# A change to a kernel

A Trainium2 kernel in raw Bass. Each change is traced through the code before it is run; then its result is given, and at the end why.

## The inputs

From the reference program:

~~~python
kernel_name = 'mk_flamingo_gated_d2_seqx_r4_d0dbe0'
~~~

The reference program's inputs, by name, type and shape:

~~~text
x: float32 [4, 512, 512]
ctx_512: float32 [4, 512, 128]
g_xattn: float32 [2]
g_ffn: float32 [2]
L0_ffn_w_gate: float32 [512, 8]
L0_ffn_w_gate_up: float32 [8, 512, 512]
L0_ffn_w_down: float32 [8, 256, 512]
L0_ffn_w_sh_gate_up: float32 [512, 2048]
L0_ffn_w_sh_down: float32 [1024, 512]
L1_ffn_gate_w: float32 [512, 32]
L1_ffn_wg: float32 [32, 512, 192]
L1_ffn_wu: float32 [32, 512, 192]
L1_ffn_wd: float32 [32, 192, 512]
L1_ffn_sg: float32 [512, 384]
L1_ffn_su: float32 [512, 384]
L1_ffn_sd: float32 [384, 512]
~~~

## The kernel

This version passes the check below. Parts that the changes do not touch are left out, as marked.

~~~python
from contextlib import ExitStack
import concourse.bass as bass
from concourse import mybir
ALU = mybir.AluOpType
ACT = mybir.ActivationFunctionType
AX = mybir.AxisListType
F32 = mybir.dt.float32
F32R = mybir.dt.float32r
I32 = mybir.dt.int32
P = 128
B, S, H = 4, 512, 512
TOK = B * S
TT = TOK // P
TPB = S // P
QH, KVH = 32, 8
D = H // QH
G = QH // KVH
KVD = KVH * D
EPS = 1e-5
UNITS = B * KVH
RING = 8
LAG_MAX, LAG_NEG, LAG_EXP, LAG_OUT = 1, 2, 3, 4
SLOTS = TPB * G
PAIR = 2 * D
# ... lines 25 to 32 stand in the diff
        order += [("max", 2 * d), ("max", 2 * d + 1)]
        order += [("turn", 0)] * (d == TURN_AT) + [("q", 0)] * (d == TURN_Q_AT and k % 2)
    return [(k, *entry) for entry in order]
RING_ORDER = [entry for k in range(KVH) for entry in ring_order(k)]
RING_BANK = {entry: i % 3 for i, entry in enumerate(RING_ORDER)}
def make_attention(nc, layer, t):
    x = t["x"]
    with ExitStack() as ctx:
        def sb(name, shape, dt=F32):
            return ctx.enter_context(nc.sbuf_tensor(f"{name}_{layer}", shape, dt))
        def sem(name):
            return t["sem"]("attn_" + name)
        score_ps = ctx.enter_context(nc.psum_tensor(f"score_ps_{layer}", [P, 2, 2, S], F32))
        ring_ps = ctx.enter_context(nc.psum_tensor(f"ring_ps_{layer}", [P, 3, S], F32))
        out_ps = ctx.enter_context(nc.psum_tensor(f"out_ps_{layer}", [P, S], F32))
        xh = sb("xh", [P, TPB, 2, KVH, PAIR])
        ctx_tok = sb("ctx_tok", [P, TT, KVD])
        ctx_T = sb("ctx_T", [P, 2, TOK])
        k_hi, k_lo = sb("k_hi", [P, 2, TOK], F32R), sb("k_lo", [P, 2, TOK], F32R)
        v_ones = sb("v_ones", [P, RING, TPB, 32])
        stats, mean_var, rstd, minus_half = t["stats"], t["mean_var"], t["rstd"], t["minus_half"]
        gate_raw = sb("gate_raw", [P, 2])
        gate = t["gates"]
        q_raw = sb("q_raw", [P, 2, S])
        q_hi, q_lo = sb("q_hi", [P, 2, 2, S], F32R), sb("q_lo", [P, 2, 2, S], F32R)
        no_max = sb("no_max", [P // 4, 2, S])
        q_turned = sb("q_turned", [P, RING, 2, S], F32R)
        k_turned = sb("k_turned", [P, RING, S], F32R)
        maxima = sb("maxima", [P, 2, SLOTS])
        max_parts = sb("max_parts", [P, 2, 2 * SLOTS], F32R)
        max_rows = sb("max_rows", [2 * SLOTS, 2, P], F32R)
# ... lines 64 to 70 stand in the diff
        x_first, x_loaded = [sem(f"x_first_{c}") for c in range(TPB)], [sem(f"x_loaded_{b}") for b in range(B)]
        ln_stats, ln_var, ln_rstd, ln_done = sem("ln_stats"), sem("ln_var"), sem("ln_rstd"), sem("ln_done")
        gate_ready, pool_set, filled = sem("gate_ready"), sem("pool_set"), sem("filled")
        k_hi_made, k_lo_made, v_gated, v_ready = sem("k_hi_made"), sem("k_lo_made"), sem("v_gated"), sem("v_ready")
        q_turns, q_copied, q_hi_made, q_split = sem("q_turns"), sem("q_copied"), sem("q_hi_made"), sem("q_split")
        second_q = sem("second_q")
        placed = [sem("placed_even"), sem("placed_odd")]
        max_scored, max_taken = sem("max_scored"), sem("max_taken")
        max_hi, max_split, max_turned, max_copied = sem("max_hi"), sem("max_split"), sem("max_turned"), sem("max_copied")
# ... lines 80 to 85 stand in the diff
                for k in range(KVH):
                    step(b, k)
            for k in range(LAG_OUT):
                step(B, k)
        def stage(b, k, lag):
            if isinstance(b, int) and not 0 <= b * KVH + k - lag < UNITS:
                return None
            return b * KVH + (k - lag)
        def batch_head(b, k, lag):
            return b + (k - lag) // KVH, (k - lag) % KVH
        def past(b, k, n):
            return not isinstance(b, int) or b * KVH + k >= n
        def turn_of(b, k):
            if k % 2 == 0 or b * KVH + k + 3 >= UNITS:
                return None
            return b * (KVH // 2) + (k + 3) // 2
        def max_place(b, k, i):
            lag, n = LAG_MAX - (i + AHEAD) // SLOTS, (i + AHEAD) % SLOTS
            return lag, n, stage(b, k, lag)
        def ring(k, what, i=0):
            return ring_ps[:, RING_BANK[k, what, i], :]
        block = ctx.enter_context(nc.Block())
        @block.sync
        def _(sp):
            def load_ctx_T(b):
                sp.dma_start(ctx_T[:, :, b * S:(b + 1) * S], t["ctx_T"][:, :, b * S:(b + 1) * S]).then_inc(ctx_T_loaded[b], 16)
            def load_x(b):
                sp.dma_start(x[:, b * TPB:(b + 1) * TPB, :],
                             t["x_rows"][b * S:(b + 1) * S, :].rearrange("(n p) d -> p n d", p=P)).then_inc(x_loaded[b], 16)
            for c in range(TPB):
                sp.dma_start(x[:, c, :], t["x_rows"][c * P:(c + 1) * P, :]).then_inc(x_first[c], 16)
            load_ctx_T(0)
            sp.dma_start(ctx_tok[:], t["ctx"].rearrange("b (n p) d -> p (b n) d", p=P)).then_inc(ctx_loaded, 16)
            def place(b, k):
                if stage(b, k, 0) is None:
                    return
                sp.wait_ge(k_lo_made, 2 * b + 2)
                sp.nop(nofuse=True)
                if past(b, k, RING):
                    sp.wait_ge(scored, b * (2 * TPB * KVH) + 2 * TPB * (k - RING + 1))
                    sp.nop(nofuse=True)
                if past(b, k, 2):
                    sp.wait_ge(placed[k % 2], b * (16 * PLACES * KVH // 2) + 16 * PLACES * (k // 2))
                    sp.nop(nofuse=True)
                half, rows = k // 4, slice((k % 4) * PAIR, (k % 4 + 1) * PAIR)
                for part, src in ((0, k_hi), (1, k_lo), (2, k_hi)):
                    sp.dma_start(k_turned[part:P:4, k, :].bitcast(F32), src[rows, half, bass.ds(b * S, S)].bitcast(F32)
# ... lines 133 to 135 left out
                sp.nop(nofuse=True)
                if (b, k) == (0, 0):
                    sp.wait_ge(second_q, 2)
                sp.nop(nofuse=True)
                for part, src in ((0, q_hi), (1, q_hi), (2, q_lo)):
                    sp.dma_start(q_turned[part:P:4, k, :, :].bitcast(F32), src[rows, half, :, :].bitcast(F32)
                                 ).then_inc(placed[k % 2], 16)
            def place_max(b, k):
                if (u := stage(b, k, LAG_NEG)) is None:
                    return
                par, slot = (k - LAG_NEG) % 2, (k - LAG_NEG) % RING
                sp.wait_ge(max_copied, u + 1)
                for part in range(2):
                    sp.dma_start(q_turned[3 + 4 * part:P:64, slot, :, :].bitcast(F32),
                                 max_rows[part * SLOTS:(part + 1) * SLOTS, par, :].bitcast(F32)).then_inc(max_placed[par], 16)
# ... lines 151 to 159 left out
        def _(pool):
# ... lines 161 to 165 left out
            pool.memset(v_ones[:, :, :, D:D + 1], 1.0).then_inc(pool_set, 1)
            pool.memset(pick[:], 0.0).then_inc(picked, 1)
            pool.wait_ge(picked, 1)
            pool.affine_select(out=pick[:], in_=pick[:], compare_op=ALU.not_equal, fill=1.0, base=0,
                               pattern=[[-P // G, G], [-1, USED]], channel_multiplier=1).then_inc(picked, 1)
# ... lines 171 to 173 left out
                pool.wait_ge(ln_var, n + b + 1)
                pool.tensor_tensor(out=rstd[:, tiles], in0=mean_var[:, tiles, 1], in1=minus_half[:, tiles], op=ALU.pow
                                   ).then_inc(ln_rstd, 1)
            def put_v(b, k):
                if (u := stage(b, k, LAG_MAX)) is None:
                    return
                bb, g = batch_head(b, k, LAG_MAX)
                if past(b, k, LAG_MAX + RING):
                    pool.wait_ge(pv_done, TPB * u + (TPB - TPB * RING))
                    pool.nop(nofuse=True)
                pool.tensor_copy(v_ones[:, (k - LAG_MAX) % RING, :, 0:D], ctx_tok[:, bass.ds(bb * TPB, TPB), g * D:(g + 1) * D]
                                 ).then_inc(v_ready, 1)
            def split_max(b, k):
                if (u := stage(b, k, LAG_NEG)) is None:
                    return
                par = (k - LAG_NEG) % 2
                pool.wait_ge(max_taken, SLOTS * u + SLOTS)
                if past(b, k, LAG_NEG + 2):
                    pool.wait_ge(max_turned, u + (-1))
                pool.nop(nofuse=True)
                pool.tensor_copy(max_parts[:, par, 0:SLOTS], maxima[:, par, :]).then_inc(max_hi, 1)
                pool.wait_ge(max_hi, u + 1)
                pool.nop(nofuse=True)
                pool.tensor_tensor(out=max_parts[:, par, SLOTS:2 * SLOTS], in0=maxima[:, par, :],
                                   in1=max_parts[:, par, 0:SLOTS].bitcast(F32), op=ALU.subtract).then_inc(max_split, 1)
            def split_q(b, k):
                if (turn := turn_of(b, k)) is None:
                    return
                pair, half = (k + 3) // 2 % 2, (k + 3) // 4 % 2
                pool.wait_ge(q_copied, turn + 1)
                if past(b, k, 5):
                    for par in range(2):
                        pool.wait_ge(placed[par], b * (16 * PLACES * KVH // 2) + 32 * PLACES * ((k + 3) // 4 - 1))
                        pool.nop(nofuse=True)
                pool.nop(nofuse=True)
                pool.tensor_copy(q_hi[:, half, pair, :], q_raw[:, pair, :]).then_inc(q_hi_made, 1)
                pool.wait_ge(q_hi_made, max(1, turn))
                pool.nop(nofuse=True)
                pool.tensor_tensor(out=q_lo[:, half, pair, :], in0=q_raw[:, pair, :], in1=q_hi[:, half, pair, :].bitcast(F32),
                                   op=ALU.subtract).then_inc(q_split, 1)
            def add_x(b, k):
                if (u := stage(b, k, LAG_OUT)) is None:
# ... lines 216 to 222 stand in the diff
            root(0)
            split_q(-1, 5)
            pool.wait_ge(ctx_loaded, 16)
            pool.wait_ge(gate_ready, 1)
            pool.tensor_scalar(ctx_tok[:], ctx_tok[:], gate[:, 0:1], None, ALU.mult).then_inc(v_gated, 1)
            def step(b, k):
                if k == 3 and b < B - 1:
                    root(b + 1)
                split_max(b, k)
                if isinstance(b, int) and b == 0 and k == LAG_MAX:
                    pool.wait_ge(v_gated, 1)
                put_v(b, k)
                split_q(b, k)
                add_x(b, k)
                if isinstance(b, int) and b == B and k >= 1:
                    root(k - 1, B)
            steps(step)
        @block.tensor
        def _(pe):
            ident, ident_r = t["ident"], t["ident_r"]
            def ring_bank_free(b, k, what, i=0):
                at = RING_ORDER.index((k, what, i))
                for back in range(1, len(RING_ORDER)):
                    k0, what, i = RING_ORDER[at - back]
                    if RING_BANK[k0, what, i] != RING_BANK[RING_ORDER[at]]:
                        continue
                    b0, k0 = (b, k0) if back <= at else (b, k0 - KVH)
                    if isinstance(b0, int) and b0 * KVH + k0 < -KVH:
                        return
                    if what == "max":
                        _, n, u = max_place(b0, k0, i)
                        if u is not None:
                            return pe.wait_ge(max_taken, SLOTS * u + n + 1)
                    elif what == "turn":
                        if (u := stage(b0, k0, LAG_OUT)) is not None:
                            pe.wait_ge(out_read, u + 1)
                        if (u := stage(b0, k0, LAG_NEG)) is not None:
                            pe.wait_ge(max_copied, u + 1)
                        if u is not None or stage(b0, k0, LAG_OUT) is not None:
                            return
                    elif -3 <= b0 * KVH + k0 < UNITS - 3:
                        return pe.wait_ge(q_copied, b0 * (KVH // 2) + (k0 + 3) // 2 + 1)
            def turn_q(b, k):
                if (turn := turn_of(b, k)) is None:
# ... lines 267 to 270 left out
                for c in range(TPB):
                    mm = pe.transpose(ring(k, "q")[:, c * P:(c + 1) * P],
                                      xh[:, c, pair, first:first + 4, :].rearrange("p u e -> p (u e)"), ident[:])
                mm.then_inc(q_turns, 1)
            def turn_max(b, k):
                if (u := stage(b, k, LAG_NEG)) is None:
                    return
                pe.wait_ge(max_split, u + 1)
                ring_bank_free(b, k, "turn")
                pe.transpose(ring(k, "turn")[0:2 * SLOTS, SLOTS * USED:SLOTS * USED + P].bitcast(F32R),
                             max_parts[:, (k - LAG_NEG) % 2, :], ident_r[:]).then_inc(max_turned, 1)
            def turn_out(b, k):
                if (u := stage(b, k, LAG_OUT)) is None:
                    return
                pe.wait_ge(out_copied, u + 1)
                if stage(b, k, LAG_NEG) is None:
                    ring_bank_free(b, k, "turn")
                if isinstance(b, int) and u == 0:
                    pe.wait_ge(picked, 2)
                for c in range(TPB):
                    mm = pe.matmul(ring(k, "turn")[:, c * G * USED:(c + 1) * G * USED], out_rows[:, c * P:(c + 1) * P],
                                   pick[:].rearrange("p h e -> p (h e)"), start=True, stop=True)
                mm.then_inc(out_turned, 1)
            def head_rows(a):
                return slice(64 * a, 64 * a + 64)
            def score_for_max(b, k, i):
                lag, n, u = max_place(b, k, i)
                if u is None:
                    return
                slot, par = (k - lag) % RING, (k - lag) % 2
                c, h = n // G, n % G
                if n == 0:
                    pe.wait_ge(placed[par], 16 * PLACES * ((u + 2 - par) // 2) if isinstance(u, int) else
                               b * (16 * PLACES * KVH // 2) + 16 * PLACES * ((k - lag) // 2 + 1))
                ring_bank_free(b, k, "max", i)
                rows = head_rows(h % 2)
                pe.matmul(ring(k, "max", i), q_turned[rows, slot, h // 2, c * P:(c + 1) * P],
                          k_turned[rows, slot, :], start=True, stop=True).then_inc(max_scored, 1)
            def score_for_exp(b, k, c, pair, a):
                lag, c = (LAG_EXP, c) if c < TPB else (LAG_EXP - 1, 0)
                if (u := stage(b, k, lag)) is None:
                    return
                slot, par = (k - lag) % RING, (k - lag) % 2
                n = 2 * c + pair
                if n == 0 and a == 1:
                    pe.wait_ge(max_placed[par], 16 * u + (32 if par == 0 else 16))
                if a == 1 and (past(b, k, lag + 1) or n >= 2):
                    pe.wait_ge(exped, 2 * TPB * u + (n - 1))
                rows = head_rows(a)
                mm = pe.matmul(score_ps[:, pair, a, :], k_turned[rows, slot, c * P:(c + 1) * P],
                               q_turned[rows, slot, pair, :], start=True, stop=True)
                if a == 0:
                    mm.then_inc(scored, 1)
            def probs_times_v(b, k, c):
                if (u := stage(b, k, LAG_EXP)) is None:
                    return
                if c == 0:
                    pe.wait_ge(v_ready, u + 1)
                    if past(b, k, LAG_EXP + 1):
                        pe.wait_ge(out_copied, u + 0)
                pe.wait_ge(exped, 2 * TPB * u + 2 * c + 2)
                for h in range(G):
                    mm = pe.matmul(out_ps[32 * h:32 * h + 32, :], v_ones[:, (k - LAG_EXP) % RING, c, :],
                                   probs[:, c % 2, h // 2, h % 2, :], start=(c == 0), stop=(c == TPB - 1))
                mm.then_inc(pv_done, 1)
            turn_q(-1, 5)
            turn_q(-1, 7)
            def step(b, k):
                for d in range(SLOTS // 2):
                    c, pair = d // 2, d % 2
                    score_for_max(b, k, 2 * d)
                    score_for_exp(b, k, c + 1, pair, 1)
                    score_for_exp(b, k, c + 1, pair, 0)
                    score_for_max(b, k, 2 * d + 1)
                    if pair == 1:
                        probs_times_v(b, k, c)
                    if d == TURN_AT:
                        turn_max(b, k)
                        turn_out(b, k)
                    if d == TURN_Q_AT:
                        turn_q(b, k)
            steps(step)
        @block.scalar
        def _(act):
            for i, g in enumerate((t["g_xattn"], t["g_ffn"])):
                act.dma_start(gate_raw[:, i:i + 1], g[layer:layer + 1].rearrange("(a n) -> a n", a=1).to_broadcast([P, 1])
                              ).then_inc(gate_loaded, 16)
            act.wait_ge(gate_loaded, 32)
            act.activation(gate[:], gate_raw[:], ACT.Tanh).then_inc(gate_ready, 1)
            def round_k(b):
                act.wait_ge(ctx_T_loaded[b], 16)
                act.activation(k_hi[:, :, b * S:(b + 1) * S], ctx_T[:, :, b * S:(b + 1) * S], ACT.Copy).then_inc(k_hi_made, 1)
            def copy_q(b, k):
                if (turn := turn_of(b, k)) is None:
                    return
                act.wait_ge(q_turns, turn + 1)
                if turn == 3:
                    act.wait_ge(second_q, 2)
# ... lines 369 to 374 stand in the diff
                act.wait_ge(scored, 2 * TPB * u + 2 * c + pair + 1)
                if past(b, k, LAG_EXP + 1) or c >= 2:
                    act.wait_ge(pv_done, TPB * u + (c - 1))
                act.activation(probs[:, c % 2, pair, :, :], score_ps[:, pair, :, :], ACT.Exp,
                               scale=float(D) ** -0.5).then_inc(exped, 1)
            def copy_out(b, k):
                if (u := stage(b, k, LAG_OUT)) is None:
                    return
                act.wait_ge(pv_done, TPB * u + TPB)
                if past(b, k, LAG_OUT + 1):
                    act.wait_ge(out_turned, u + 0)
                act.activation(out_rows[:], out_ps[:], ACT.Copy).then_inc(out_copied, 1)
            def step(b, k):
                if b == 0 and k in (2, 4, 6):
                    round_k(k // 2)
                for n in range(2 * TPB):
# ... lines 391 to 396 stand in the diff
            copy_q(-1, 5)
            copy_q(-1, 7)
            steps(step)
        @block.vector
        def _(dve):
            def moments_of_tile(b, c):
                i = b * TPB + c
                dve.bn_stats(stats[:, i, :], x[:, i, :]).then_inc(ln_stats, 1)
            def moments_of_batch(b, n=0):
                dve.wait_ge(ln_stats, 2 * TPB * (n + b) + TPB)
                for i in range(b * TPB, (b + 1) * TPB):
                    dve.bn_aggr(mean_var[:, i, :], stats[:, i, :]).then_inc(ln_stats, 1)
                dve.wait_ge(ln_stats, 2 * TPB * (n + b) + 2 * TPB)
                var = mean_var[:, b * TPB:(b + 1) * TPB, 1]
                dve.tensor_scalar(var, var, EPS, None, ALU.add).then_inc(ln_var, 1)
            def normalize(b, c):
                tile = slice(b * TPB + c, b * TPB + c + 1) if isinstance(b, int) else bass.ds(b * TPB + c, 1)
                dve.tensor_scalar(xh[:, c, :, :, :].rearrange("p a u e -> p u a e"),
                                  x[:, tile, :].rearrange("p t (u a e) -> p (t u) a e", u=KVH, a=2),
                                  mean_var[:, tile, 0:1].rearrange("p a o -> p (a o)"), rstd[:, tile],
                                  ALU.subtract, ALU.mult).then_inc(ln_done, 1)
            def next_batch(b, k, n):
                c, rest = divmod(n, 4)
                if b + 1 >= B or rest:
                    return
                if k == 2:
                    if c == 0:
                        dve.wait_ge(x_loaded[b + 1], 16)
                    moments_of_tile(b + 1, c)
                elif k == 3 and c == 0:
                    moments_of_batch(b + 1)
                elif k == 3 and c < TPB - 1:
                    split_k(b + 1, c - 1)
                elif k == KVH // 2:
                    if c == 0:
                        dve.wait_ge(ln_rstd, b + 2)
                        dve.wait_ge(q_turns, b * (KVH // 2) + KVH // 2)
                    normalize(b + 1, c)
            def split_k(b, half):
                dve.wait_ge(k_hi_made, b + 1)
                cols = slice(b * S, (b + 1) * S)
                dve.tensor_tensor(k_lo[:, half, cols], ctx_T[:, half, cols], k_hi[:, half, cols].bitcast(F32), ALU.subtract
                                  ).then_inc(k_lo_made, 1)
            def split_second_q():
                dve.wait_ge(q_copied, 2)
                dve.tensor_copy(q_hi[:, 0, 1, :], q_raw[:, 1, :]).then_inc(second_q, 1)
                dve.wait_ge(second_q, 1)
                dve.tensor_tensor(q_lo[:, 0, 1, :], q_raw[:, 1, :], q_hi[:, 0, 1, :].bitcast(F32), ALU.subtract).then_inc(second_q, 1)
            for c in range(TPB):
                dve.wait_ge(x_first[c], 16)
                moments_of_tile(0, c)
            moments_of_batch(0)
            dve.wait_ge(ln_rstd, 1)
            for c in range(TPB):
                normalize(0, c)
            for half in range(2):
                split_k(0, half)
            split_second_q()
            def take_max(b, k, i):
                lag, n, u = max_place(b, k, i)
                if u is None:
                    return
                par, c, h = (k - lag) % 2, n // G, n % G
                if n == 0 and past(b, k, lag + 2):
                    dve.wait_ge(max_split, u + (-1))
# ... lines 462 to 489 stand in the diff
                    for c in range(TPB):
                        moments_of_tile(k - 1, c)
# ... lines 492 to 500 stand in the diff
SCHED = P + 8
PRODUCTS = ((0, 0), (0, 1), (1, 0))
SOFT_SEMS = ("gathered_a", "gathered_b", "accumulated_a", "accumulated_b")
def make_ffn(nc, layer, t):
    x, gate = t["x"], t["gates"][:, 1:2]
    E, F, FS, K = t["E"], t["F"], t["FS"], t["K"]
    HC = H // P
    FC = FS // P
    FK = 2
    FW = F // FK
    NBK = 2
    ROWS = TOK + P
    PAIRS = TT * K
    HOTS = min(4, 2 * HC * F // 512)
    EVERY, DOWN = (4 * HC, 0) if layer == 0 else (3, TPB * FC)
    GU = 6 * HC * FC // EVERY
    TABLE_BANK = 4
    def hots_by(g, done, down=0):
        return (g - 1) * (GU + DOWN) + done // EVERY + down
    with ExitStack() as ctx:
        def sb(name, shape, dt=F32):
            return ctx.enter_context(nc.sbuf_tensor(f"{name}_f{layer}", shape, dt))
        def sem(name):
            return t["sem"]("ffn_" + name)
        def soft_sem(name):
            return t["soft_sems"][layer][name]
        def dram(name, shape, dt=F32):
            return nc.dram_tensor(f"{name}_f{layer}", shape, dt, kind="Internal").ap()
        bank = ctx.enter_context(nc.psum_tensor(f"bank_f{layer}", [P, 8, 512], F32))
        xh_rows = dram("xh_rows", (ROWS, H))
        acc_rows = t["out"] if layer == 1 else dram("acc_rows", (ROWS, H))
        sched_dram = dram("sched_dram", (P, 3), I32)
        stats, mean_var, rstd, minus_half = t["stats"], t["mean_var"], t["rstd"], t["minus_half"]
        with ExitStack() as first_use:
            xh = first_use.enter_context(nc.sbuf_tensor(f"xh_f{layer}", [P, 2, TPB, H], F32))
        x_parts = sb("x_parts", [P, 2, HC, S], F32R)
        w_router = sb("w_router", [P, HC, E])
        logits_T = sb("logits_T", [E, S])
        logits = sb("logits", [P, TT, E])
        with ExitStack() as first_use:
            first_use.enter_context(nc.sbuf_tensor(f"w_gu_even_f{layer}", [P, HC, 2 * F], F32))
            slot_hot = first_use.enter_context(nc.sbuf_tensor(f"slot_hot_f{layer}", [P, HOTS, P], F32R))
# ... lines 543 to 562 left out
        ones_e, before, before_n = sb("ones_e", [P, E]), sb("before", [P, E]), sb("before_n", [P, E])
# ... lines 564 to 584 left out
        ln_stats, ln_var, ln_rstd, ln_done = sem("ln_stats"), sem("ln_var"), sem("ln_rstd"), sem("ln_done")
        weights_in, spare_stored, const_set = (sem(n) for n in ("weights_in", "spare_stored", "const_set"))
        router_in = sem("router_in")
        xh_stored = [sem("xh_stored_even"), sem("xh_stored_odd")]
        xt_turned, xt_copied, lT_done, lT_copied, l_turned, logits_in = (sem(n) for n in
            ("xt_turned", "xt_copied", "lT_done", "lT_copied", "l_turned", "logits_in"))
        shifted, activated, chain = sem("shifted"), sem("activated"), sem("chain")
        mask_ready, ranked, ranks_read, y0_added = sem("mask_ready"), sem("ranked"), sem("ranks_read"), sem("y0_added")
        sched_ready, sched_out, sched_in = sem("sched_ready"), sem("sched_out"), sem("sched_in")
        places_ready, slot_hot_made, tile_hot_made, hot_used = (sem(n) for n in
            ("places_ready", "slot_hot_made", "tile_hot_made", "hot_used"))
        table_ready = sem("table_ready")
        gu_done, silu_done, h_done, y_done, y_read = (sem(n) for n in ("gu_done", "silu_done", "h_done", "y_done", "y_read"))
        acc_set, expert_w = sem("acc_set"), sem("expert_w")
        in_cols, gathered, xg_turned, xg_copied = sem("in_cols"), [soft_sem("gathered_a"), soft_sem("gathered_b")], sem("xg_turned"), sem("xg_copied")
        egu_done, esilu_done, eh_done, eh_turned, eh_copied, ey_done, ey_copied = (sem(n) for n in
            ("egu_done", "esilu_done", "eh_done", "eh_turned", "eh_copied", "ey_done", "ey_copied"))
        gu_hi_done, gu_split, dn_hi_done, dn_split, xg_hi, eh_hi = (sem(n) for n in
            ("gu_hi_done", "gu_split", "dn_hi_done", "dn_split", "xg_hi", "eh_hi"))
        sx_hi, sx_split, sw_hi, sw_split = sem("sx_hi"), sem("sx_split"), sem("sw_hi"), sem("sw_split")
        gate_done = sem("gate_done")
        out_cols = sem("out_cols")
# ... lines 607 to 612 left out
        def _(sp):
# ... lines 614 to 625 left out
            def load_expert(e, half):
                for piece in range(2):
                    if not isinstance(e, int):
                        sp.wait_ge(gu_split, 2 * e + (piece - 3))
                        sp.nop(nofuse=True)
                    rows, n = slice(piece * HC // 2, (piece + 1) * HC // 2), HC * F
                    sp.dma_start(w_gu[:, half, rows, :].rearrange("p c f -> p (c f)"),
                                 t["w_gu"](e)[:, :, piece * n:(piece + 1) * n].rearrange("a p n -> p (a n)")).then_inc(expert_w, 16)
                    sp.wait_ge(expert_w, 48 * e + (16 * piece + 16))
                    sp.nop(nofuse=True)
                if not isinstance(e, int):
                    sp.wait_ge(dn_split, e - 1)
                    sp.nop(nofuse=True)
# ... lines 639 to 656 left out
            with sp.Fori(1, E // 2) as pair:
                for half in range(2):
                    e = pair * 2 + half
                    sp.wait_ge(expert_w, 48 * e)
                    sp.nop(nofuse=True)
# ... lines 662 to 664 left out
            sp.nop(nofuse=True)
            sp.wait_ge(accumulated[1], turns * 16)
            sp.nop(nofuse=True)
        @block.gpsimd
        def _(pool):
# ... lines 670 to 698 left out
            for f in range(FC):
                pool.wait_ge(silu_done, f + 1)
                pool.tensor_tensor(out=h_T[:, f, :], in0=silu_T[:, f % NBK, :], in1=h_T[:, f, :], op=ALU.mult
# ... lines 702 to 722 left out
            def gather(i, half):
                pool.wait_ge(in_cols, i + 1)
                pool.nop(nofuse=True)
# ... lines 726 to 731 left out
            def scatter(i, half, others):
                pool.wait_ge(out_cols, i + 1)
                pool.wait_ge(ey_copied, i + 1)
                if others is not None:
                    pool.wait_ge(accumulated[1 - half], others)
                    pool.nop(nofuse=True)
                pool.indirect_dma_start(acc_rows, bass.IndirectOffsetOnAxis(ap=idx_out[:, half:half + 1], axis=0),
                                        y_tok[:, half, :], None, compute_op=ALU.add).then_inc(accumulated[half], 16)
            def step(i, half, others=None):
                if others is None:
# ... lines 742 to 756 left out
            with pool.Fori(2, turns) as turn:
                step(turn * 2 + 1, 1)
                step(turn * 2 + 2, 0)
# ... lines 760 to 765 left out
        def _(pe):
# ... lines 767 to 785 left out
            def turn_logits(b):
# ... lines 787 to 789 left out
                pe.nop(nofuse=True)
# ... lines 791 to 874 left out
            def gate_up(i, half, e):
# ... lines 876 to 879 left out
                n, par = 0, pe.snap(e % 2)
                for d in range(HC):
                    for x_part, w_part in PRODUCTS:
                        mm = pe.matmul(bank[:, half, 0:2 * F], xg_T[:, half, x_part, d, :],
                                       w_gu_parts[:, bass.ds(par, 1), w_part, d, :].rearrange("p a f -> p (a f)"),
# ... lines 885 to 894 left out
            def down(i, half, e, before=None):
                pe.wait_ge(eh_copied, i + 1)
                if before is not None:
# ... lines 898 to 901 left out
                n, par = 0, pe.snap(e % 2)
                for f in range(FK):
                    for h_part, w_part in PRODUCTS:
                        mm = pe.matmul(bank[:, 2 + half, :], hg_T[:, half, h_part, f, :],
                                       w_dn_parts[:, bass.ds(par, 1), w_part, f, :].rearrange("p a f -> p (a f)"),
# ... lines 907 to 945 left out
        def _(act):
            def copy_batch(b):
                for c in range(TPB):
                    act.wait_ge(xt_turned, TPB * b + c + 1)
                    act.activation(xT[:, :, bass.ds(b * S + c * P, P)], bank[:, c % 2, :].rearrange("p (d m) -> p d m", d=HC),
                                   ACT.Copy).then_inc(xt_copied, 1)
            def copy_logits_T(b):
# ... lines 953 to 955 left out
                act.activation(logits_T[:], bank[0:E, 2, :], ACT.Copy).then_inc(lT_copied, 1)
            def copy_logits(b):
                act.wait_ge(l_turned, b + 1)
                act.activation(logits[:, b * TPB:(b + 1) * TPB, :].rearrange("p t e -> p (t e)"),
                               bank[:, 3, 0:TPB * E], ACT.Copy).then_inc(logits_in, 1)
# ... lines 961 to 976 left out
            def shared_x_hi(g):
                act.wait_ge(gu_done, g * FC)
                act.activation(x_parts[:, 0, :, :], xT[:, :, g * S:(g + 1) * S], ACT.Copy).then_inc(sx_hi, 1)
            def shared_w_hi(n):
                f = n % FC
                for o, w in ((0, w_sh_gate), (1, w_sh_up)):
                    act.wait_ge(gate_done if o == 0 else gu_done, n)
                    act.activation(w_sh_parts[:, o, 0, :, :], w[:, :, f * P:(f + 1) * P], ACT.Copy).then_inc(sw_hi, 1)
            def shared_silu(g, f):
# ... lines 986 to 989 left out
                if g == 0:
                    act.activation(h_T[:, f, :], bank[:, 2 * (n % NBK) + 1, :], ACT.Copy)
# ... lines 992 to 998 left out
            for c in range(TPB):
                act.wait_ge(y_done, c + 1)
                act.activation(y0(c), bank[:, 6 + c % 2, :], ACT.Copy, scale=gate[:, 0:1]).then_inc(y_read, 1)
# ... lines 1002 to 1011 left out
            def gu_hi(e, piece):
                act.wait_ge(expert_w, 48 * e + (16 * piece + 16))
                par = e % 2 if isinstance(e, int) else act.snap(e % 2)
                rows = slice(piece * HC // 2, (piece + 1) * HC // 2)
                act.activation(w_gu_parts[:, bass.ds(par, 1), 0, rows, :].rearrange("p a d f -> p (a d f)"),
                               w_gu[:, bass.ds(par, 1), rows, :].rearrange("p a d f -> p (a d f)"), ACT.Copy
                               ).then_inc(gu_hi_done, 1)
            def dn_hi(e):
                act.wait_ge(expert_w, 48 * e + 48)
                par = e % 2 if isinstance(e, int) else act.snap(e % 2)
                act.activation(w_dn_parts[:, bass.ds(par, 1), 0, :, :].rearrange("p a f h -> p (a f h)"),
                               w_dn[:, bass.ds(par, 1), :, :].rearrange("p a f h -> p (a f h)"), ACT.Copy).then_inc(dn_hi_done, 1)
            def x_hi(i, half):
# ... lines 1025 to 1027 left out
                act.activation(xg_T[:, half, 0, :, :].rearrange("p d m -> p (d m)"), bank[:, 6, :], ACT.Copy).then_inc(xg_hi, 1)
            def h_hi(i, half, before=None):
                act.wait_ge(eh_turned, i + 1)
                if before is not None:
# ... lines 1032 to 1034 left out
                act.activation(hg_T[:, half, 0, :, :].rearrange("p f m -> p (f m)"), bank[0:FW, 7, 0:FK * P], ACT.Copy
# ... lines 1036 to 1041 left out
            def y_out(i, half, before=None):
                act.wait_ge(ey_done, i + 1)
                if before is not None:
# ... lines 1045 to 1048 left out
                act.activation(idx_out[:, half:half + 1], row, ACT.Copy).then_inc(out_cols, 1)
                act.activation(y_tok[:, half, :], bank[:, 2 + half, :], ACT.Copy, scale=weight).then_inc(ey_copied, 1)
# ... lines 1051 to 1086 left out
            with act.Fori(1, turns) as turn:
                step(turn * 2 + 1, 1)
                step(turn * 2 + 2, 0)
# ... lines 1090 to 1094 left out
        def _(dve):
            def normalize(i):
# ... lines 1097 to 1101 left out
                dve.tensor_scalar(xh[:, (i // TPB) % 2, i % TPB, :], x[:, i, :], mean_var[:, i, 0:1], rstd[:, i:i + 1],
                                  ALU.subtract, ALU.mult).then_inc(ln_done, 1)
# ... lines 1104 to 1116 left out
            def then(ins, signal=None, value=None):
                if signal is not None:
# ... lines 1119 to 1124 left out
            def over_e(a):
                return a[:, :, None].to_broadcast([P, TT, E])
            dve.wait_ge(const_set, CONSTS)
            if layer == 0:
# ... lines 1129 to 1133 left out
                then(dve.reciprocal(stat2[:], stat1[:]))
                then(dve.tensor_tensor(prob[:], prob[:], over_e(stat2), ALU.mult))
# ... lines 1136 to 1140 left out
            kth = top[:, :, K - 1:K].to_broadcast([P, TT, E])
# ... lines 1142 to 1144 left out
            then(dve.tensor_scalar(stat1[:], stat1[:], -1.0, float(K), ALU.mult, ALU.add))
            flat = "p t e -> p (t e)"
            then(dve.tensor_tensor_scan(tmp[:].rearrange(flat), reset_e[:].rearrange(flat), tied[:].rearrange(flat), 0.0,
                                        ALU.mult, ALU.add))
            then(dve.tensor_tensor(tmp[:], tmp[:], over_e(stat1), ALU.is_le))
            then(dve.tensor_tensor(tied[:], tied[:], tmp[:], ALU.mult))
# ... lines 1151 to 1154 left out
            then(dve.reciprocal(stat2[:], stat1[:]))
            then(dve.tensor_scalar(stat2[:], stat2[:], gate[:, 0:1], None, ALU.mult))
            then(dve.tensor_tensor(weight[:], prob[:], over_e(stat2), ALU.mult))
# ... lines 1158 to 1160 left out
            then(dve.tensor_tensor_scan(cum_t[:].rearrange(flat_t), reset_t[:].rearrange(flat_t), total_t[:].rearrange(flat_t),
                                        0.0, ALU.mult, ALU.add))
# ... lines 1163 to 1168 left out
            then(dve.tensor_tensor_scan(ends_f[:], ones_e[:], tiles_f[:], 0.0, ALU.mult, ALU.add))
            then(dve.tensor_tensor(expert_base[:], ends_f[:], tiles_f[:], ALU.subtract))
            then(dve.tensor_scalar(expert_base[:], expert_base[:], float(P), 1.0, ALU.mult, ALU.add))
            then(dve.tensor_tensor(row1[:], above[:], expert_base[:, None, :].to_broadcast([P, TT, E]), ALU.add))
            then(dve.tensor_tensor(row1[:], row1[:], mask[:], ALU.mult))
# ... lines 1174 to 1181 left out
            then(dve.tensor_copy(entry[:, :, :, 0], token_f[:, :, None].to_broadcast([P, TT, K])))
            def weights_of(k):
                then(dve.tensor_tensor(tmp[:], row1[:], top_rows[:, :, k:k + 1].to_broadcast([P, TT, E]), ALU.is_equal))
                then(dve.tensor_tensor(tmp[:], tmp[:], weight[:], ALU.mult))
# ... lines 1186 to 1188 left out
            def over_t(a):
                return a[:, :, None].to_broadcast([P, E, TT])
            first_to, last_from = before, before_n
            def experts_ended():
                then(dve.tensor_copy(ends_i[:], ends_f[:]))
                then(dve.tensor_scalar(before[:], ends_f[:], tile_f[:, 0:1], None, ALU.is_le))
                then(dve.tensor_tensor(before_n[:], before[:], tiles_f[:], ALU.mult))
                then(dve.tensor_reduce(ncol[:, 0:1], before[:], AX.X, ALU.add))
                then(dve.tensor_reduce(ncol[:, 1:2], before_n[:], AX.X, ALU.add))
            def next_expert():
                then(dve.tensor_scalar(next_e[:], ncol[:, 0:1], 1.0, None, ALU.add))
                then(dve.tensor_scalar(has_next[:], next_e[:], float(E), None, ALU.is_lt))
                then(dve.tensor_tensor(next_e[:], next_e[:], has_next[:], ALU.mult))
                then(dve.tensor_tensor(has_next[:], ncol[:, 1:2], tile_f[:], ALU.is_equal))
            def schedule_of():
                then(dve.tensor_tensor(sched_f[:, 1:2], next_e[:], has_next[:], ALU.mult))
                then(dve.tensor_scalar(sched_f[:, 0:1], ncol[:, 0:1], float(E - 1), None, ALU.min))
                then(dve.tensor_scalar(turns_i[:, 0:1], ends_i[:, E - 1:E], 1, None, ALU.logical_shift_right))
                then(dve.tensor_scalar(turns_i[:, 1:2], turns_i[:, 0:1], 2.0, -1.0, ALU.mult, ALU.add))
                then(dve.tensor_scalar(turns_i[:, 2:3], turns_i[:, 0:1], 2.0, -2.0, ALU.mult, ALU.add))
            def turn_counts():
# ... lines 1210 to 1212 left out
                then(dve.tensor_scalar(turns_i[:, 5:6], turns_i[:, 0:1], 2.0, -4.0, ALU.mult, ALU.add))
            def last_tokens():
                then(dve.tensor_scalar(first_to[:], cum_t[:, :, TT - 1], float(P), None, ALU.min))
                then(dve.tensor_scalar(last_from[:], tiles_f[:], float(P), float(-P), ALU.mult, ALU.add))
                then(dve.tensor_tensor(total_t[:], cum_t[:], over_t(last_from), ALU.is_le))
                then(dve.tensor_reduce(last_from[:], total_t[:], AX.X, ALU.add))
            def first_tokens():
                then(dve.tensor_tensor(total_t[:], cum_t[:], over_t(first_to), ALU.is_lt))
                then(dve.tensor_scalar(meets[:], first_to[:], float(P), float(TT), ALU.is_lt, ALU.mult))
                then(dve.tensor_reduce(first_to[:], total_t[:], AX.X, ALU.add))
                then(dve.tensor_tensor(first_to[:], first_to[:], meets[:], ALU.add))
            def experts_meet():
                then(dve.tensor_tensor(meets[:, 0:E - 1], first_to[:, 1:E], last_from[:, 0:E - 1], ALU.is_ge))
                then(dve.tensor_copy(meets[:, E - 1:E], ones_e[:, 0:1]))
                then(dve.scalar_tensor_tensor(meets[:], ends_f[:], tile_f[:, 0:1], meets[:], ALU.is_equal, ALU.mult))
                then(dve.tensor_reduce(has_next[:], meets[:], AX.X, ALU.add))
            def landing_counts():
# ... lines 1230 to 1232 left out
                then(dve.tensor_scalar(sched_i[:, 2:3], next_e[:], 16.0, 16.0, ALU.mult, ALU.max))
                dve.tensor_copy(sched_i[:, 0:2], sched_f[:]).then_inc(sched_ready, 1)
            def tile_one_hot(n):
# ... lines 1236 to 1238 left out
                dve.scalar_tensor_tensor(tile_hot[:, n % HOTS, :, :], count_f[:, None, :].to_broadcast([P, 3, P]),
                                         tile_of[:, i, k:k + 1],
                                         entry[:, i, k, :, None].bitcast(F32).to_broadcast([P, 3, P]),
                                         ALU.is_equal, ALU.mult).then_inc(tile_hot_made, 1)
# ... lines 1243 to 1259 left out
            def gu_lo(e, piece):
                dve.wait_ge(gu_hi_done, 2 * e + (piece + 1))
                par = e % 2 if isinstance(e, int) else dve.snap(e % 2)
                rows = slice(piece * HC // 2, (piece + 1) * HC // 2)
                parts = w_gu_parts[:, bass.ds(par, 1), :, rows, :].rearrange("p a s d f -> p (a s) (d f)")
                dve.tensor_tensor(parts[:, 1, :], w_gu[:, bass.ds(par, 1), rows, :].rearrange("p a d f -> p (a d f)"),
                                  parts[:, 0, :].bitcast(F32), ALU.subtract).then_inc(gu_split, 1)
            def finish_table():
                dve.wait_ge(hot_used, PAIRS)
                part = tmp[:].rearrange("p t e -> p (t e)")[:, 0:P]
                then(dve.scalar_tensor_tensor(part, bank[:, TABLE_BANK, 0:P], 0.5, spare_f[:].to_broadcast([P, P]),
                                              ALU.is_lt, ALU.mult))
# ... lines 1272 to 1285 left out
            for n in range(FC, B * FC):
# ... lines 1287 to 1295 left out
                dve.tensor_tensor(h_T[:, f, :], silu_T[:, n % NBK, :], bank[:, 2 * (n % NBK) + 1, :], ALU.mult
# ... lines 1297 to 1308 left out
                for c in range(TPB):
# ... lines 1310 to 1317 left out
                    dve.scalar_tensor_tensor(xc, bank[:, 6 + c % 2, :], gate[:, 0:1], xc, ALU.mult, ALU.add).then_inc(y_read, 1)
# ... lines 1319 to 1338 left out
            def dn_lo(e):
                dve.wait_ge(dn_hi_done, e + 1)
                par = e % 2 if isinstance(e, int) else dve.snap(e % 2)
                parts = w_dn_parts[:, bass.ds(par, 1), :, :, :].rearrange("p a s f h -> p (a s) (f h)")
                dve.tensor_tensor(parts[:, 1, :], w_dn[:, bass.ds(par, 1), :, :].rearrange("p a f h -> p (a f h)"),
# ... lines 1344 to 1357 left out
            def times_up(i, half):
# ... lines 1359 to 1361 left out
                dve.tensor_tensor(h_tok[:, half, :], silu_g[:, half, :], bank[:, half, F:2 * F], ALU.mult).then_inc(eh_done, 1)
# ... lines 1363 to 1396 left out
            with dve.Fori(1, turns) as turn:
                step(turn * 2 + 1, 1)
                step(turn * 2 + 2, 0)
# ... lines 1400 to 1404 left out
def build_program(nc, arg, out):
    with ExitStack() as ctx:
# ... lines 1407 to 1418 left out
        def sem(name):
            if name not in sems:
                sems[name] = ctx.enter_context(nc.semaphore(name))
            return sems[name]
# ... lines 1423 to 1433 left out
        shared = {"sem": sem, "soft_sems": soft_sems, "x": x, "ident": ident, "ident_r": ident_r, "gates": gates,
# ... lines 1435 to 1453 left out
def kernel(**inputs):
# ... lines 1455 to 1459 left out
    turned = np.asarray(inputs["ctx_512"]).transpose(2, 0, 1).reshape(2, KVH // 2, 1, D, TOK)
    laid_out = {name: inputs[name] for name in INPUTS}
    laid_out["ctx_T"] = np.broadcast_to(turned, (2, KVH // 2, 2, D, TOK)).reshape(2, P, TOK).transpose(1, 0, 2)
    def by_partition(w, rows):
        e, n, f = w.shape
        return w.reshape(e, n // rows, rows, f).transpose(0, 2, 1, 3)
# ... lines 1466 to 1479 left out
~~~

## The check

Each version is built for the chip and then run in the instruction-level simulator with its race detector on. The run must end, and the outputs must be finite and agree with the reference within bounds. A version can fail by a data race, a semaphore race, a deadlock, NaN or inf, wrong values, a read of memory that it has not written, or a refusal by the build. The simulator fills memory that was never written with NaN and refuses most reads of bytes that still belong to an earlier tile. The race detector takes semaphore waits and drains, with what follows from them, as order. Queue order serves between TensorE's matmuls and transposes, except in the row-tile case below; on another engine it does not order a compute instruction's write after an earlier compute instruction's read, whatever the distance. It also counts as data races, when nothing orders them, two engines on one PSUM bank and 32-partition quadrant, reads included; two matmuls from different row tiles of one tiling mode into one bank and quadrant; and two Pool instructions in which different Q7 cores both read or both write the same 16 partitions, the cores being counted from each operand's start partition. A wait on an engine's compute instruction covers its earlier compute instructions. Most reads of SBUF or PSUM bytes last written under another tensor's name are refused, padding included.

## Change 1, to the kernel above

~~~diff
--- before.py
+++ after.py
@@ -25,8 +25,8 @@
 PLACES = 7
 AHEAD = 4
 USED = D + 1
-TURN_AT, TURN_Q_AT, SCALE_AT = 2, 5, 6
-COPY_OUT_AT, COPY_Q_AT = 1, 6
+TURN_AT, TURN_Q_AT, INVERT_AT = 2, 5, 8
+COPY_OUT_AT, COPY_TURN_AT, COPY_Q_AT = 1, 3, 6
 def ring_order(k):
     order = []
     for d in range(SLOTS // 2):
@@ -64,7 +64,7 @@
         pick = sb("pick", [P, G, USED])
         probs = sb("probs", [P, 2, 2, 2, S])
         out_rows = sb("out_rows", [P, S])
-        recip = sb("recip", [P, SLOTS])
+        recip, turned_out = sb("recip", [P, SLOTS]), sb("turned_out", [P, SLOTS * USED])
         scaled = sb("scaled", [P, SLOTS, D])
         ctx_loaded, gate_loaded = sem("ctx_loaded"), sem("gate_loaded")
         ctx_T_loaded = [sem(f"ctx_T_loaded_{b}") for b in range(B)]
@@ -80,6 +80,7 @@
         max_placed = [sem("max_placed_even"), sem("max_placed_odd")]
         scored, exped, pv_done = sem("scored"), sem("exped"), sem("pv_done")
         out_copied, out_turned, picked = sem("out_copied"), sem("out_turned"), sem("picked")
+        out_scaled = sem("out_scaled")
         recip_ready, out_read, x_added = sem("recip_ready"), sem("out_read"), sem("x_added")
         def steps(step):
             for b in range(B):
@@ -216,7 +217,14 @@
                     return
                 bb, g = batch_head(b, k, LAG_OUT)
                 xu = x[:, bass.ds(bb * TPB, TPB), g * (G * D):(g + 1) * (G * D)]
-                pool.wait_ge(out_read, u + 1)
+                rows = turned_out[:].rearrange("p (n e) -> p n e", n=SLOTS)
+                pool.wait_ge(recip_ready, u + 1)
+                if u >= 1:
+                    pool.wait_ge(x_added, u)
+                pool.nop(nofuse=True)
+                pool.tensor_tensor(out=scaled[:], in0=rows[:, :, 0:D], in1=recip[:, :, None].to_broadcast([P, SLOTS, D]),
+                                   op=ALU.mult).then_inc(out_scaled, 1)
+                pool.wait_ge(out_scaled, u + 1)
                 pool.nop(nofuse=True)
                 pool.tensor_tensor(out=xu, in0=xu, in1=scaled[:].rearrange("p (c h) d -> p c (h d)", c=TPB), op=ALU.add
                                    ).then_inc(x_added, 1)
@@ -369,6 +377,22 @@
                 elif turn >= 2:
                     act.wait_ge(q_split, max(1, turn - 2))
                 act.activation(q_raw[:, (k + 3) // 2 % 2, :], ring(k, "q"), ACT.Copy).then_inc(q_copied, 1)
+            def copy_turned(b, k):
+                if (u := stage(b, k, LAG_OUT)) is None:
+                    return
+                act.wait_ge(out_turned, u + 1)
+                if u >= 1:
+                    act.wait_ge(out_scaled, u)
+                act.activation(turned_out[:], ring(k, "turn")[:, 0:SLOTS * USED], ACT.Copy).then_inc(out_read, 1)
+            def copy_max(b, k):
+                if (u := stage(b, k, LAG_NEG)) is None:
+                    return
+                par = (k - LAG_NEG) % 2
+                act.wait_ge(max_turned, u + 1)
+                if past(b, k, LAG_NEG + 2):
+                    act.wait_ge(max_placed[par], 16 * u + (0 if par == 0 else -16))
+                act.activation(max_rows[:, par, :], ring(k, "turn")[0:2 * SLOTS, SLOTS * USED:SLOTS * USED + P], ACT.Copy
+                               ).then_inc(max_copied, 1)
             def exp(b, k, c, pair):
                 if (u := stage(b, k, LAG_EXP)) is None:
                     return
@@ -391,6 +415,9 @@
                     exp(b, k, n // 2, n % 2)
                     if n == COPY_OUT_AT:
                         copy_out(b, k)
+                    if n == COPY_TURN_AT:
+                        copy_turned(b, k)
+                        copy_max(b, k)
                     if n == COPY_Q_AT:
                         copy_q(b, k)
             round_k(0)
@@ -462,28 +489,13 @@
                 dve.wait_ge(max_scored, SLOTS * u + n + 1)
                 col = (2 * (h % 2) + h // 2) * TPB + c
                 dve.tensor_reduce(maxima[:, par, col:col + 1], ring(k, "max", i), AX.X, ALU.max).then_inc(max_taken, 1)
-            def copy_max(b, k):
-                if (u := stage(b, k, LAG_NEG)) is None:
-                    return
-                par = (k - LAG_NEG) % 2
-                dve.wait_ge(max_turned, u + 1)
-                if (out := stage(b, k, LAG_OUT)) is not None:
-                    dve.wait_ge(out_turned, out + 1)
-                if past(b, k, LAG_NEG + 2):
-                    dve.wait_ge(max_placed[par], 16 * u + (0 if par == 0 else -16))
-                dve.tensor_copy(max_rows[:, par, :], ring(k, "turn")[0:2 * SLOTS, SLOTS * USED:SLOTS * USED + P]
-                                ).then_inc(max_copied, 1)
-            def scale_out(b, k):
+            def invert_sums(b, k):
                 if (u := stage(b, k, LAG_OUT)) is None:
                     return
-                turned_out = ring(k, "turn")[:, 0:SLOTS * USED].rearrange("p (n e) -> p n e", n=SLOTS)
-                dve.wait_ge(out_turned, u + 1)
-                dve.reciprocal(recip[:], turned_out[:, :, D]).then_inc(recip_ready, 1)
-                dve.wait_ge(recip_ready, u + 1)
-                if past(b, k, LAG_OUT + 1):
-                    dve.wait_ge(x_added, u + 0)
-                dve.tensor_tensor(scaled[:], turned_out[:, :, 0:D],
-                                  recip[:, :, None].to_broadcast([P, SLOTS, D]), ALU.mult).then_inc(out_read, 1)
+                dve.wait_ge(out_read, u + 1)
+                if u >= 1:
+                    dve.wait_ge(out_scaled, u)
+                dve.reciprocal(recip[:], turned_out[:].rearrange("p (n e) -> p n e", n=SLOTS)[:, :, D]).then_inc(recip_ready, 1)
             def step(b, k):
                 if b == B and k >= 1:
                     dve.wait_ge(x_added, KVH * k)
@@ -492,9 +504,8 @@
                     moments_of_batch(k - 1, B)
                 for n in range(SLOTS):
                     take_max(b, k, n)
-                    if n == SCALE_AT:
-                        copy_max(b, k)
-                        scale_out(b, k)
+                    if n == INVERT_AT:
+                        invert_sums(b, k)
                     next_batch(b, k, n)
             steps(step)
             dve.wait_ge(x_added, UNITS)
~~~

### Trace

1. Hunks in order.
 - Constants: `SCALE_AT` becomes `INVERT_AT = 8`, and `COPY_TURN_AT = 3` is new.
 - SBUF: `turned_out` [P, SLOTS*USED] is new. SLOTS = 16 and USED = 17, so it holds 272 fp32, 1088 B.
 - Semaphore `out_scaled` is new.
 - Pool `add_x`: now multiplies `turned_out` by `recip` into `scaled`, then adds to `x`. It touches `recip_ready`, `x_added`, `out_scaled`.
 - ACT: new `copy_turned` (ring bank to `turned_out`, `out_read`) and `copy_max` (ring bank to `max_rows`, `max_copied`), called after exp n = 3.
 - DVE: `copy_max` and `scale_out` are removed. `invert_sums` writes `recip` from `turned_out`, after `take_max` 8.

2. Index types. `if u >= 1:` needs an integer. `steps` uses `for b in range(B)`, `for k in range(KVH)` and then `step(B, k)`, so `stage` gives integers. For LAG_OUT = 4, u = 0 comes at (0,4), u = 4 at (1,0), and u = 28..31 at (4,0..3). Every semaphore sees 32 units. Closed.

3. Legality and space. Pool reads only SBUF (`turned_out`, `recip`, `scaled`, `x`), so the Trainium skill's rule that GpSimd never touches PSUM is kept. ACT reads PSUM and writes SBUF; an F32R output of ACT.Copy already appears for `k_hi`. The DVE reciprocal reads a stride-17 view of shape [P,16] and writes [P,16]. The printed attention tensors come to about 166 KB per partition, `x` adds 32 KiB and small constants add little, about 200 KB against roughly 208 KiB (212,992 B). Growth is 1088 B, leaving over 10 KB among the printed tensors. `SCALE_AT` has no remaining printed use.

4. First writes. `turned_out` is written whole, 272 columns, by `copy_turned` before `out_read`; `turn_out` filled all of those columns with four matmuls of G*USED = 68. `recip` follows `out_read`; `scaled` follows `recip_ready`. `copy_max` reads partitions 0:32, columns 272:400, exactly what `turn_max` writes.

5. PSUM bank of "turn". The old DVE `copy_max` also waited `out_turned`, because `turn_out` on PE writes the same bank after `turn_max`. The new `copy_max` has only `act.wait_ge(max_turned, u + 1)`. Can ACT read while PE is still writing?
 - At (0,4): `copy_turned` comes first on ACT and waits `out_turned` >= 1. That wait is ahead in the ACT queue and covers the last PE write, so `copy_max` (u = 2) is also after it.
 - At (0,2) and (0,3): `copy_turned` returns early, but `turn_out` returns early too, so only `turn_max` writes the bank.
 - At (4,2): `copy_max` is absent and `turn_out` calls `ring_bank_free` itself.
 Both ACT reads come before the next PE write: `ring_bank_free` on "turn" waits `out_read` u+1 and `max_copied` u+1. DVE no longer reads this bank at that time, and its earlier reads of it are behind `max_taken`.

6. Reuse of `turned_out`. Unit u = 1 at (0,5): ACT waits `out_scaled` >= 1, the Pool multiply of unit 0. That multiply waited `recip_ready` >= 1, so DVE's read of column D is covered as well. Middle, u = 12: `out_scaled` >= 12. Last, u = 31: >= 31. Each value is the count after unit u-1, so writes and reads alternate strictly.

7. Reuse of `recip` and `scaled`. DVE writes `recip` for u after `out_scaled` >= u, which is after Pool read unit u-1. Pool writes `scaled` for u after `x_added` >= u, the add of unit u-1. The add then waits `out_scaled` >= u+1 on its own producer, which is needed because the Trainium skill says consecutive Pool instructions are no barrier between Q7 cores. All operands start at partition 0, so cores own the same partitions.

8. Reuse of `max_rows`. For u = 2 (par 0) the wait is `max_placed[0]` >= 32: two DMAs of 16 each for unit 0. For u = 3 (par 1): 48-16 = 32, the two DMAs of unit 1. For u = 31: 496-16 = 480 = 15 units × 32. Full counts, so the DMA reads have ended. SP `place_max` and PE wait `max_copied`, whose only incrementer is now ACT.

9. Waits lost with the DVE blocks. DVE lost waits on `max_turned`, `out_turned`, `max_placed`, `recip_ready` and `x_added`.
 - `maxima` is guarded by its own `max_split` wait.
 - `xh` in `normalize` is guarded by `q_turns`.
 - At (4,1) DVE rewrites `stats` and `mean_var`, which earlier DVE instructions read. DVE first waits `x_added` >= 8; Pool's add followed `recip_ready` from a much later DVE instruction, which covers its earlier reads for that batch's normalization. `mean_var` reads by Pool are covered by `ln_rstd` and the same Pool wait.
 - Pool writes `x` after DVE's `normalize` reads: batch 1 is normalized at (0,4), and unit 8 is added at (1,4) after `recip_ready` >= 9. That covers the read.

10. Deadlock within a step, at (1,0), u_out = 4. In `RING_ORDER` the turn entry is index 6 of its head, after max 0..5. The same bank's next user is index 9, max 8, at PE d = 4.
 - That PE wait needs ACT's `copy_turned` and `copy_max`, after exp n = 3.
 - Exp n = 3 needs `scored` for c = 1, pair 1, issued at PE d = 1. Earlier n = 2 needs d = 0; n = 0,1 were scored in the previous step.
 - ACT `copy_out` after n = 1 needs `pv_done` of the previous step's d = 7. PE `turn_out` at d = 2 needs that `out_copied`.
 - PE at d = 3 needs `exped` up to exp n = 3, which precedes the new copies. So nothing before d = 4 needs the copies.
 - DVE `invert_sums` stands after `take_max` 8, which itself needs the bank freed by ACT, so it blocks nothing that ACT needs in this step.

11. Deadlock across steps. ACT `copy_turned` at step s waits `out_scaled` of Pool step s-1. Pool reaches it after `split_q(s-1)`, which needs `copy_q` at ACT n = 6 of step s-1 and placements of older units. For (1,1) the `placed` wait is 448 per parity, units 0..7, placed by about step 7; their `place_max` neighbours need only ACT copies of those older steps. The multiply also needs `recip_ready` from DVE step s-1, after n = 8. Pool's `split_max` at step s then follows and feeds `turn_max` at PE d = 2. All edges point backwards, so no cycle appears.
 At PE d = 6, `max_placed` for the LAG_NEG unit needs `copy_max` of the same step at ACT n = 3. That is earlier than exp n = 4, and no exp it needs waits on d = 6.
 At (4,1) Pool does `add_x` for unit 29, needing DVE n = 8, and then `root(0, B)`. DVE has already issued its moments at the step's start after `x_added` >= 8. Closed.

12. Semaphores. `out_read` and `max_copied` are incremented only by ACT, `recip_ready` only by DVE, `out_scaled` only by Pool. `out_scaled` comes from the same `sem` helper, which stores it in `sems`; the handling between layers stands in lines left out and is not judged.

13. Values. Column D is the sum and 0:D the weighted values; `rows[:, :, 0:D] * recip` keeps the (c, h) order n = c*G + h, and the add uses `"p (c h) d -> p c (h d)"` as before. `copy_max` is a plain copy, as the DVE copy was.

14. Weighing. No fault was found. The riskiest new access is ACT's `copy_max` read of the shared "turn" bank without its own `out_turned` wait. The line that closes it is `act.wait_ge(out_turned, u + 1)` in `copy_turned`, ahead of it in the same queue. The forecast is a pass.

Verdict before the run: it passes the check (chance of passing: 88 in 100).

### Result

The version passed the check. It also gave the right result on a Trainium2 chip.

## Why change 1 passed

A near version deadlocked:

~~~text
DeadlockException: Deadlock detected!
simulate(): machine quiescent with 11 timeline(s) still parked — deadlock:
  The program has branches, so an instruction said to be still to come may never run.
  Core 0: PL is stuck at I-743 (EventSemaphore, just before kernel.py:225): attn_recip_ready (Sem156) is 0 and must be >= 1. Nothing found on this core adds to it.
  Core 0: PE is stuck at I-1681 (EventSemaphore, just before kernel.py:288): attn_max_split (Sem144) is 3 and must be >= 4. PL I-754 (TensorTensor, kernel.py:198) would add 1, but comes 7 instructions after I-743, where PL is stuck; 60 more instructions would add to it.
[cut]
~~~

From that version to this one:

~~~diff
--- before.py
+++ after.py
@@ -505,4 +505,6 @@
                 for n in range(SLOTS):
                     take_max(b, k, n)
+                    if n == INVERT_AT:
+                        invert_sums(b, k)
                     next_batch(b, k, n)
             steps(step)
~~~

The change turns one DVE routine into a chain over three engines, and every link needs its increment. ACT's `copy_turned` raises `out_read`; DVE's `invert_sums` waits for it, writes `recip` and raises `recip_ready`; Pool's `add_x` waits `pool.wait_ge(recip_ready, u + 1)`, multiplies, and raises `out_scaled`.

The only source of `recip_ready` is the call `invert_sums(b, k)` under `if n == INVERT_AT:`. The near version lacks exactly that call. Its message shows Pool at I-743 with attn_recip_ready at 0, needing 1, and nothing on the core that adds to it. That is `add_x` for unit 0, at step (0,4). Pool's queue then stops before the next `split_max`: units 0 to 2 give attn_max_split 3, and PE's `turn_max` for unit 3 needs 4. I-754, which would add it, stands behind I-743.

With the call, the order also closes without a cycle. ACT copies the turned bank after exp n = 3, PE reuses that bank for max 8, and DVE inverts after `take_max` 8. Both reuse waits, on `out_scaled` with value u, refer to the previous unit. In the shared bank, `act.wait_ge(out_turned, u + 1)` stands ahead of `copy_max` in ACT's queue.

The deciding rule, that a wait needs a reachable increment, comes from the code and the message.

The trace in hindsight. The forecast was right. Steps 10 and 11 decided it, by placing `invert_sums` after `take_max` 8 and tracing waits of the new chain back to earlier events. Steps 5 to 8 closed the bank and buffer reuse. No step's conclusion proved false, but step 7 gives the wrong reason for the wait on `out_scaled`: the rule about Q7 cores concerns partitions that another core wrote, and here, as the step itself says, each core reads its own; the wait gives the order that the check takes from semaphores. Recounted: 272 columns, `max_placed` 32, 32 and 480, the `placed` wait of 448, and unit 29 at (4,1) all hold. Step 12 left the handling of `out_scaled` between layers open because those lines are left out; the passing run settles that for the simulator. Step 3's total took the small constants as a guess, and the build settles that it fits.

To carry over. When one engine's work is split into a chain over several engines, find for each new wait the call that reaches its increment, not only the function that contains it. Then check where that call sits in its queue against the waits that must come before it.
